# A change to a kernel

A Trainium2 kernel in raw Bass. Each change is traced through the code before it is run; then its result is given, and at the end why.

## The inputs

The reference program's inputs, by name, type and shape:

~~~text
x: float32 [4, 1024, 256]
ctx_1024: float32 [4, 77, 256]
g_xattn: float32 [1]
g_ffn: float32 [1]
L0_xattn_Wq: float32 [256, 256]
L0_xattn_Wk: float32 [256, 256]
L0_xattn_Wv: float32 [256, 256]
L0_xattn_Wo: float32 [256, 256]
L0_xattn_bq: float32 [256]
L0_xattn_bk: float32 [256]
L0_xattn_bv: float32 [256]
L0_xattn_bo: float32 [256]
L0_ffn_Wg: float32 [256, 8]
L0_ffn_W1: float32 [8, 256, 512]
L0_ffn_W2: float32 [8, 512, 256]
~~~

## The kernel

This version passes the check below. Parts that the changes do not touch are left out, as marked.

~~~python
from contextlib import ExitStack
import numpy as np
import concourse.bass as bass
from concourse import mybir
F32 = mybir.dt.float32
F32R = mybir.dt.float32r
BF16 = mybir.dt.bfloat16
I32 = mybir.dt.int32
ALU = mybir.AluOpType
ACT = mybir.ActivationFunctionType
AX = mybir.AxisListType
P = 128
B, S, D = 4, 1024, 256
KEYS = 77
HEADS, DH = 16, 16
E, H = 8, 512
EPS = 1e-5
LOW = -3e38
N = B * S
NT = N // P
DC = D // P
HC = H // P
UNITS = 2 * NT
UH = HEADS // 2
UC = UH * KEYS
QH = UH // 2
QC = QH * KEYS
KC = -(-UC // P)
UPAD = KC * P
WIN = 3
VW = DH + 1
HEAD0 = [min(P * i // KEYS, UH - WIN) for i in range(KC)]
GT = 2
NG = NT // GT
GPB = NG // B
CHOICES = 2
NJ = (CHOICES * N + E * (P - 1)) // P
NJE = NJ + NJ % 2
NC = NT * CHOICES
XBUF = 5
XG = 9
TP = 8
RL = 4
HW = 512
# ... lines 45 to 65 left out
def build(nc, x, ctx_in, g_xattn, g_ffn, wq, wk, wv, wo, bq, bk, bv, bo, wg, w1, w2, consts, out):
    _, at = constants()
    x1_dram = nc.dram_tensor("x1_scratch", (N, D), F32).ap()
    xn2_dram = nc.dram_tensor("xn2_scratch", (N, D), F32).ap()
    y_dram = nc.dram_tensor("y_scratch", (CHOICES * N + NJ * P, D), F32).ap()
# ... lines 71 to 76 left out
    with ctx:
        def sem(name):
            return ctx.enter_context(nc.semaphore(name))
        def place(stack, name, shape, dt=F32):
            return stack.enter_context(nc.sbuf_tensor(name, shape, dt))
        cst = place(ctx, "cst", [P, at["iota"][0]])
        C = lambda name: cst[:, at[name][0]:at[name][1]]
# ... lines 84 to 86 left out
        gates = place(ctx, "gates", [P, 2])
        tg = place(ctx, "tg", [P, 2])
# ... lines 89 to 100 left out
        EW = DC * H
# ... lines 102 to 161 left out
        with ExitStack() as r:
            PART = NT // 2
# ... lines 164 to 186 left out
        with ExitStack() as m:
# ... lines 188 to 199 left out
            CT = 4
        YW = CT * CHOICES * D
        y_in = [w[:, i * YW:(i + 1) * YW].bitcast(F32).rearrange("p (t k d) -> p t k d", k=CHOICES, d=D)
                for w in (w1hi, w1lo) for i in range(E * EW // YW)]
        pair = [ctx.enter_context(nc.psum_tensor(f"pair{i}", [P, 2, HW], F32)) for i in range(4)]
        bank = [pair[i // 2][:, i % 2, :] for i in range(8)]
# ... lines 206 to 208 left out
        d_const, d_ctx, d_wk, d_wv, d_wq, d_wo, d_bk, d_bq, d_bv, d_bo, d_gate = (
            sem("d_" + n) for n in ("const", "ctx", "wk", "wv", "wq", "wo", "bk", "bq", "bv", "bo", "gate"))
# ... lines 211 to 216 left out
        p_init, p_xb, p_wlo = (sem("p_" + n) for n in ("init", "xb", "wlo"))
        p_kblock, p_klo, p_wqo, v_bo, v_bvw, v_ctxT, t_bo, a_wq, a_wo = (
            sem(n) for n in ("p_kblock", "p_klo", "p_wqo", "v_bo", "v_bvw", "v_ctxT", "t_bo", "a_wq", "a_wo"))
        p_own, p_nr1, p_nr2, p_xnT, p_q = (sem("p_" + n) for n in ("own", "nr1", "nr2", "xnT", "q"))
        a_xn, a_xn2, a_xnTf, a_qf = (sem("a_" + n) for n in ("xn", "xn2", "xnTf", "qf"))
        v_bn1, v_bn2, v_max, v_recip, v_ones = (sem("v_" + n) for n in ("bn1", "bn2", "max", "recip", "ones"))
        t_ctx, t_k, t_v = (sem("t_" + n) for n in ("ctx", "k", "v"))
        t_xnT, t_q, t_score, t_probT, t_pv, t_attnT, t_wo, t_xn2T, t_logit = (
            sem("t_" + n) for n in ("xnT", "q", "score", "probT", "pv", "attnT", "wo", "xn2T", "logit"))
        a_tanh, a_ctxT, a_kT, a_khi = (sem("a_" + n) for n in ("tanh", "ctxT", "kT", "khi"))
        a_xnT, a_q, a_exp, a_probT, a_attnT, a_xn2T, a_whi = (
            sem("a_" + n) for n in ("xnT", "q", "exp", "probT", "attnT", "xn2T", "whi"))
        v_init, v_kblock, v_klo, v_vals, v_var1, v_sub, v_attn, v_attnT = (
            sem("v_" + n) for n in ("init", "kblock", "klo", "vals", "var1", "sub", "attn", "attnT"))
# ... lines 231 to 234 left out
        d_cst2 = sem("d_cst2")
        t_rank, t_list = sem("t_rank"), sem("t_list")
        d_x1all = sem("d_x1all")
        d_xg = [sem(f"d_xg{i}") for i in range(XG)]
        d_ys = [sem(f"d_ys{i}") for i in range(2)]
        d_yin = [sem(f"d_yin{i}") for i in range(NT // CT)]
        d_out = sem("d_out")
        t_xgT, t_h, t_hT, t_y = (sem("t_" + n) for n in ("xgT", "h", "hT", "y"))
        a_xgT, a_relu, a_hT, a_y = (sem("a_" + n) for n in ("xgT", "relu", "hT", "y"))
        v_xgT, v_hsq, v_hT, v_out = (sem("v_" + n) for n in ("xgT", "hsq", "hT", "out"))
        SLOTS = range(-9, UNITS + 14)
        UB = UNITS // B
        def tile_at(s, lag):
            t, odd = divmod(s - lag, 2)
            return t if not odd and 0 <= t < NT else None
        def group_at(s, lead):
            g, off = divmod(s + lead, 2 * GT)
            return g if not off and 0 <= g < NG else None
        attnT_tile = lambda s: tile_at(s, 3)
        wo_tile = lambda s: tile_at(s, 4)
        norm2_stats = lambda s: tile_at(s, 5)
        norm2_apply = lambda s: tile_at(s, 6)
        xn2T_tile = lambda s: tile_at(s, 7)
        logit_tile = lambda s: tile_at(s, 8)
        norm1_stats = lambda s: group_at(s, 9)
        norm1_apply = lambda s: group_at(s, 8)
        xnT_group = lambda s: group_at(s, 7)
        q_group = lambda s: group_at(s, 5)
        count_group = lambda s: group_at(s, -14)
        def value_step(s):
            for b in range(B):
                at_slots = [-9, -6, -5, -2, -1] if b == 0 else [UB * b - k for k in (15, 11, 7, 4, 3)]
                if s in at_slots:
                    return b * KC + at_slots.index(s)
        def key_step(s):
            for b in range(B):
                for c in range(DC):
                    if s == (c - 5 if b == 0 else UB * b - 12 + 4 * c):
                        return b, c
        def key_split(s):
            step = key_step(s)
            if step and step[0] == 0:
                return step
            step = key_step(s - 1)
            return step if step and step[0] else None
        def weight_piece(s):
            return s // 8 if s % 8 == 2 and 0 <= s // 8 < E else None
        def unit(u):
            return u if 0 <= u < UNITS else None
        def shared_steps(s):
            steps = (("xn2T", xn2T_tile(s)), ("logit", logit_tile(s)), ("count", count_group(s)),
                     ("attnT", attnT_tile(s)), ("wo", wo_tile(s)), ("xnT", xnT_group(s)), ("q", q_group(s)), ("value", value_step(s)))
            return [step for step in steps if step[1] is not None]
# ... lines 288 to 294 left out
        def route_plan(s):
            plan = []
            for lag, names in ((11, first_steps), (12, second_steps[:4]), (13, second_steps[4:]),
                               (14, [None, None] + place_steps), (17, rank_steps)):
                g = group_at(s, -lag)
                if g is not None:
                    plan += [name and (name, g) for name in names]
            return plan
        route_order = [step for s in SLOTS for step in route_plan(s) if step]
        routed_at = {step: n + 2 for n, step in enumerate(route_order)}
        ROUTED = 1 + len(route_order)
        x1_stores = [GT * len(range(i, NG, XBUF)) for i in range(XBUF)]
        def part_of(w, e):
            return w[:, e * EW:(e + 1) * EW]
        def key_block(b, c):
            return (kT[:, c, b * KEYS:(b + 1) * KEYS].unsqueeze(1).broadcast_to([P, UH, KEYS]),
                    C("kmask").unsqueeze(2).broadcast_to([P, UH, KEYS]))
        def ctx_copies(c):
            return (ctxT[:, c, :, :].rearrange("p b (r k) -> p b r k", k=KEYS),
                    bank[c][:, 0:B * KEYS].rearrange("p (b k) -> p b k", k=KEYS).unsqueeze(2).broadcast_to([P, B, 3, KEYS]))
        block = ctx.enter_context(nc.Block())
        @block.sync
        def _(sp):
            sp.dma_start(cst[:, :], consts[:, 0:at["iota"][0]]).then_inc(d_const, 16)
            sp.dma_start(wk_sb[:, :, :], wk.rearrange("(c p) n -> p c n", p=P)).then_inc(d_wk, 16)
            def load_x(g):
                if g >= XBUF:
                    sp.wait_ge(d_x1[g % XBUF], 16 * GT * (g // XBUF))
                    sp.wait_ge(a_xn2, GT * (g - XBUF + 1))
                sp.dma_start(xs[g % XBUF][:, :, :], x_rows[:, GT * g:GT * g + GT, :]).then_inc(d_x[g % XBUF], 16)
            load_x(0)
            sp.dma_start(wq_sb[:, :, :], wq.rearrange("(c p) n -> p c n", p=P)).then_inc(d_wq, 16)
            load_x(1)
            sp.dma_start(wo_sb[:, :, :], wo.rearrange("(c p) n -> p c n", p=P)).then_inc(d_wo, 16)
            sp.dma_start(wg_sb[:, :, :], wg.rearrange("(c p) n -> p c n", p=P)).then_inc(d_wo, 16)
            for g in range(2, XBUF):
                load_x(g)
            def load_w1(k):
                if k >= 2:
                    sp.wait_ge(p_wlo, k - 1)
                sp.dma_start(raw[k % 2][:, :].rearrange("p (c n) -> p c n", c=DC),
                             w1[k].rearrange("(c p) n -> p c n", p=P)).then_inc(d_raw[k % 2], 16)
            load_w1(0)
            load_w1(1)
            for s in SLOTS:
# ... lines 340 to 343 left out
                if t is not None:
                    sp.wait_ge(v_x1, t + 1)
                    sp.dma_start(x1_rows[:, t, :], xs[t // GT % XBUF][:, t % GT, :]).then_inc(d_x1[t // GT % XBUF], 16)
                t = norm2_apply(s)
                if t is not None:
                    sp.wait_ge(a_xn2, t + 1)
                    sp.dma_start(xn2_dram[t * P:(t + 1) * P, :], xn2[:, :]).then_inc(d_xn2, 16)
                    if t % GT == GT - 1 and t // GT + XBUF < NG:
                        load_x(t // GT + XBUF)
            def load_w2(k):
                if k >= 4:
                    sp.wait_ge(p_w2lo, k - 3)
                sp.dma_start(raw2[k % 4][:, :].rearrange("p (c n) -> p c n", c=HC),
                             w2[k].rearrange("(c p) n -> p c n", p=P)).then_inc(d_raw2[k % 4], 16)
            sp.wait_ge(p_wlo, E)
            for k in range(2):
                load_w2(k)
            sp.wait_ge(v_logit, NT)
            sp.wait_ge(d_xn2, 16 * NT)
            for i in range(XBUF):
                sp.wait_ge(d_x1[i], 16 * x1_stores[i])
            sp.dma_start(cst2[:, :], consts[:, at["iota"][0]:]).then_inc(d_cst2, 16)
            for k in range(2, E):
                load_w2(k)
            sp.wait_ge(p_w2lo, E)
            sp.wait_ge(v_places, 1)
            sp.dma_start(x1_all[:, :, :], x1_rows).then_inc(d_x1all, 16)
            for i in range(2):
                sp.wait_ge(d_ys[i], 16 * len(range(i, NJ, 2)))
            for c in range(NT // CT):
                sp.dma_start(y_in[c], y_rows[:, c * CT:(c + 1) * CT, :, :]).then_inc(d_yin[c], 16)
            for c in range(NT // CT):
                sp.wait_ge(v_out, c + 1)
                sp.dma_start(out_rows[:, c * CT:(c + 1) * CT, :], x1_all[:, c * CT:(c + 1) * CT, :]).then_inc(d_out, 16)
            sp.wait_ge(d_out, 16 * (NT // CT))
        @block.gpsimd
        def _(pool):
            pool.memset(ones[:, :], 1.0).then_inc(p_init, 1)
            pool.memset(half[:, :], -0.5).then_inc(p_init, 1)
            pool.memset(vals[:, :, :, :, :], 0.0).then_inc(p_init, 1)
            for c in range(DC):
                pool.dma_start(bk_sb[:, c:c + 1], bk[c * P:(c + 1) * P].unsqueeze(1)).then_inc(d_bk, 16)
            for c in range(DC):
                pool.dma_start(bq_sb[:, c:c + 1], bq[c * P:(c + 1) * P].unsqueeze(1)).then_inc(d_bq, 16)
            for c in range(DC):
                pool.dma_start(bv_sb[:, c:c + 1], bv[c * P:(c + 1) * P].unsqueeze(1)).then_inc(d_bv, 16)
            pool.dma_start(bo_sb[:, :], bo.partition_broadcast(P)).then_inc(d_bo, 16)
            pool.wait_ge(a_wq, 1)
            pool.tensor_tensor(wqlo[:, :, :], wq_sb[:, :, :], wqhi[:, :, :].bitcast(F32), ALU.subtract).then_inc(p_wqo, 1)
            pool.wait_ge(a_wo, 1)
            pool.tensor_tensor(wolo[:, :, :], wo_sb[:, :, :], wohi[:, :, :].bitcast(F32), ALU.subtract).then_inc(p_wqo, 1)
            pool.wait_ge(p_init, 2)
            own = [0]
            def link(ins):
                own[0] += 1
                ins.then_inc(p_own, 1)
                pool.wait_ge(p_own, own[0])
            def scales(mv, ve, rs, nm, nr, done):
                pool.tensor_scalar(nm, mv[:, :, 0], -1.0, None, ALU.mult)
                link(pool.tensor_scalar(ve, mv[:, :, 1], EPS, None, ALU.add))
                link(pool.tensor_tensor(rs, ve, half[:, 0:ve.shape[1]], ALU.pow))
                pool.tensor_tensor(nr, nm, rs, ALU.mult).then_inc(done, 1)
            for s in SLOTS:
                t = norm2_stats(s)
# ... lines 408 to 417 left out
                if g is not None:
                    pool.wait_ge(a_xn, g + 1)
                    pool.wait_ge(v_bo, 1)
                    bo_b = bo_sb[:, :].unsqueeze(1).broadcast_to([P, GT, D])
                    pool.tensor_tensor(xs[g % XBUF][:, :, :], xs[g % XBUF][:, :, :], bo_b, ALU.add).then_inc(p_xb, 1)
                step = key_split(s)
                if step and step[0]:
                    b, c = step
                    n = DC * (b - 1) + c
                    pool.wait_ge(v_klo, DC)
                    pool.wait_ge(a_khi, DC + n + 1)
                    pool.tensor_tensor(klo[b % 2][:, c, :], kblock[:, :, :].rearrange("p h k -> p (h k)"),
                                       khi[b % 2][:, c, :].bitcast(F32), ALU.subtract).then_inc(p_klo, 1)
                step = key_step(s)
                if step and step[0]:
                    b, c = step
                    pool.wait_ge(p_klo, DC * (b - 1) + c)
                    pool.wait_ge(v_klo, DC)
                    pool.tensor_tensor(kblock[:, :, :], *key_block(b, c), ALU.mult).then_inc(p_kblock, 1)
                g = xnT_group(s - 1)
                if g is not None:
                    pool.wait_ge(a_xnT, g + 1)
                    pool.tensor_tensor(xnTlo[:, :, :], xnT[:, :, :], xnThi[:, :, :].bitcast(F32),
                                       ALU.subtract).then_inc(p_xnT, 1)
                g = q_group(s - 1)
                if g is not None:
                    pool.wait_ge(a_q, g + 1)
                    pool.tensor_tensor(qTlo[g % 2][:, :, :], qT[:, :, :], qThi[g % 2][:, :, :].bitcast(F32),
                                       ALU.subtract).then_inc(p_q, 1)
                k = weight_piece(s)
                if k is not None:
                    pool.wait_ge(a_whi, k + 1)
                    pool.tensor_tensor(part_of(w1lo, k), raw[k % 2][:, :], part_of(w1hi, k).bitcast(F32),
                                       ALU.subtract).then_inc(p_wlo, 1)
            pool.wait_ge(v_logit, NT)
            pool.wait_ge(d_xn2, 16 * NT)
            for i in range(XBUF):
                pool.wait_ge(d_x1[i], 16 * x1_stores[i])
            for k in range(E):
                pool.wait_ge(a_w2hi, k + 1)
                pool.tensor_tensor(part_of(w2lo, k), raw2[k % 4][:, :], part_of(w2hi, k).bitcast(F32),
                                   ALU.subtract).then_inc(p_w2lo, 1)
            pool.wait_ge(v_gather, 1)
            def gather(j):
                if j >= XG:
                    pool.wait_ge(t_xgT, j - XG + 1)
                pool.indirect_dma_start(xg[j % XG][:, :], None, xn2_dram[:, :],
                                        bass.IndirectOffsetOnAxis(ap=gather_at[:, j:j + 1], axis=0)).then_inc(d_xg[j % XG], 16)
# ... lines 466 to 472 left out
                pool.indirect_dma_start(y_dram[:, :], bass.IndirectOffsetOnAxis(ap=scatter_at[:, j:j + 1], axis=0),
                                        y_sb[j % 2][:, :], None).then_inc(d_ys[j % 2], 16)
        @block.scalar
        def _(act):
            act.dma_start(ctx_sb[:, :, :], ctx_in.rearrange("b k d -> k b d")).then_inc(d_ctx, 16)
            act.dma_start(wv_sb[:, :, :], wv.rearrange("(c p) n -> p c n", p=P)).then_inc(d_wv, 16)
            act.dma_start(gates[:, 0:1], g_xattn.partition_broadcast(P)).then_inc(d_gate, 16)
            act.dma_start(gates[:, 1:2], g_ffn.partition_broadcast(P)).then_inc(d_gate, 16)
            act.wait_ge(t_ctx, 1)
            act.activation(*ctx_copies(0), ACT.Copy).then_inc(a_ctxT, 1)
            act.wait_ge(d_wq, 16)
            act.activation(wqhi[:, :, :], wq_sb[:, :, :], ACT.Copy).then_inc(a_wq, 1)
            act.wait_ge(d_bk, 16 * DC)
            for c in range(DC):
                act.wait_ge(t_k, c + 1)
                act.activation(kT[:, c, :], bank[2 + c][:, 0:B * KEYS], ACT.Identity,
                               bias=bk_sb[:, c:c + 1]).then_inc(a_kT, 1)
            act.wait_ge(d_wo, 32)
            act.activation(wohi[:, :, :], wo_sb[:, :, :], ACT.Copy).then_inc(a_wo, 1)
            act.wait_ge(d_gate, 32)
            act.activation(tg[:, :], gates[:, :], ACT.Tanh).then_inc(a_tanh, 1)
            act.wait_ge(d_bq, 16 * DC)
            for s in SLOTS:
                u = unit(s - 1)
                if u is not None:
                    if u >= 2:
                        act.wait_ge(t_pv, u - 1)
                    act.wait_ge(t_probT, 2 * u + 1)
                    act.activation(probT[u % 2][:, 0:3, :].rearrange("p c n -> p (c n)"), t_bank[0][:, 0:3 * P],
                                   ACT.Copy).then_inc(a_probT, 1)
                    act.wait_ge(t_probT, 2 * u + 2)
                    act.activation(probT[u % 2][:, 3:KC, :].rearrange("p c n -> p (c n)"), t_bank[1][:, 0:(KC - 3) * P],
                                   ACT.Copy).then_inc(a_probT, 1)
                g = xnT_group(s - 1)
                if g is not None:
                    act.wait_ge(a_xnTf, g + 1)
                    act.wait_ge(t_q, g)
                    act.activation(xnThi[:, :, :], xnT[:, :, :], ACT.Copy).then_inc(a_xnT, 1)
                g = q_group(s - 1)
                if g is not None:
                    act.wait_ge(a_qf, g + 1)
                    if g >= 2:
                        act.wait_ge(t_score, 2 * GT * (g - 1))
                    act.activation(qThi[g % 2][:, :, :], qT[:, :, :], ACT.Copy).then_inc(a_q, 1)
                t = norm2_apply(s)
                if t is not None:
# ... lines 519 to 521 left out
                    act.activation(xn2[:, :], xs[t // GT % XBUF][:, t % GT, :], ACT.Identity,
                                   bias=nr2[:, 0:1], scale=rs2[:, 0:1]).then_inc(a_xn2, 1)
                t = xn2T_tile(s)
                if t is not None:
                    act.wait_ge(t_xn2T, t + 1)
                    act.wait_ge(t_logit, t)
                    act.activation(xn2T[:, :, :], shared_place["xn2T", t][:, 0:D].rearrange("p (c n) -> p c n", n=P),
                                   ACT.Copy).then_inc(a_xn2T, 1)
                u = unit(s + 1)
                if u is not None:
                    act.wait_ge(v_sub, u + 1)
                    act.activation(prob[u % 2][:, 0:UC], prob[u % 2][:, 0:UC], ACT.Exp,
                                   scale=DH ** -0.5).then_inc(a_exp, 1)
                t = attnT_tile(s)
                if t is not None:
                    act.wait_ge(t_attnT, t + 1)
                    act.wait_ge(t_wo, t)
                    act.activation(attnThi[:, :, :], shared_place["attnT", t][:, 0:D].rearrange("p (c n) -> p c n", n=P),
                                   ACT.Copy).then_inc(a_attnT, 1)
                g = xnT_group(s)
                if g is not None:
                    act.wait_ge(t_xnT, g + 1)
                    act.wait_ge(p_xnT, g)
                    act.activation(xnT[:, :, :].rearrange("p c n -> p (c n)"), shared_place["xnT", g],
                                   ACT.Copy).then_inc(a_xnTf, 1)
                g = q_group(s)
                if g is not None:
                    act.wait_ge(t_q, g + 1)
                    act.wait_ge(p_q, g)
                    for c in range(DC):
                        ins = act.activation(qT[:, c, :], shared_place["q", g][:, c * GT * P:(c + 1) * GT * P],
                                             ACT.Identity, bias=bq_sb[:, c:c + 1])
                    ins.then_inc(a_qf, 1)
                g = norm1_apply(s)
                if g is not None:
# ... lines 557 to 559 left out
                    for i in range(GT):
                        ins = act.activation(xn[:, i, :], xs[g % XBUF][:, i, :], ACT.Identity,
                                             bias=nr1[:, i:i + 1], scale=rs1[:, i:i + 1])
                    ins.then_inc(a_xn, 1)
                step = key_split(s)
                if step:
                    b, c = step
                    n = DC * b + c
                    if b:
                        act.wait_ge(p_kblock, n - DC + 1)
                    else:
                        act.wait_ge(v_kblock, n + 1)
                    act.activation(khi[b % 2][:, c, :], kblock[:, :, :].rearrange("p h k -> p (h k)"),
                                   ACT.Copy).then_inc(a_khi, 1)
                k = weight_piece(s)
                if k is not None:
                    act.wait_ge(d_raw[k % 2], 16 * (k // 2 + 1))
                    act.activation(part_of(w1hi, k), raw[k % 2][:, :], ACT.Copy).then_inc(a_whi, 1)
            for k in range(E):
                act.wait_ge(d_raw2[k % 4], 16 * (k // 4 + 1))
                act.activation(part_of(w2hi, k), raw2[k % 4][:, :], ACT.Copy).then_inc(a_w2hi, 1)
            def store_y(j):
                act.wait_ge(t_y, j + 1)
                if j >= 2:
                    act.wait_ge(d_ys[j % 2], 16 * (j // 2))
                act.activation(y_sb[j % 2][:, :], bank[6 + j % 2][:, 0:D], ACT.Copy).then_inc(a_y, 1)
            for j in range(-3, NJ + 1):
                if j == 3:
# ... lines 588 to 591 left out
                if 0 <= j < NJ:
# ... lines 593 to 595 left out
                    act.activation(hThi[j % 2][:, :, :].rearrange("p c n -> p (c n)"), bank[2 + j % 2][:, :],
                                   ACT.Copy).then_inc(a_hT, 1)
                if j + 3 < NJ:
                    i = j + 3
# ... lines 600 to 602 left out
                    act.activation(xgThi[i % 2][:, :, :].rearrange("p c n -> p (c n)"), bank[4 + i % 2][:, 0:D],
                                   ACT.Copy).then_inc(a_xgT, 1)
                if 0 <= j + 2 < NJ:
                    i = j + 2
                    act.wait_ge(t_h, i + 1)
                    act.wait_ge(v_hsq, i)
                    act.activation(hrelu[:, :], bank[i % 2][:, :], ACT.Relu).then_inc(a_relu, 1)
            store_y(NJ - 1)
        @block.tensor
        def _(pe):
            def three_pass(dst, hi_l, lo_l, hi_r, lo_r, n):
                passes = [(l, r) for l, r in ((hi_l, hi_r), (hi_l, lo_r), (lo_l, hi_r))]
                for k in range(n):
                    for i, (l, r) in enumerate(passes):
                        mm = pe.matmul(dst, l(k), r(k), start=(k == 0 and i == 0), stop=(k == n - 1 and i == 2))
                return mm
# ... lines 619 to 624 left out
                mm.then_inc(t_ctx, 1)
            pe.wait_ge(d_wk, 16)
            pe.wait_ge(a_ctxT, 1)
            pe.wait_ge(v_ctxT, 1)
            for c in range(DC):
                for d in range(DC):
                    mm = pe.matmul(bank[2 + c][:, 0:B * KEYS], wk_sb[:, d, c * P:(c + 1) * P],
                                   ctxT[:, d, :, 0:KEYS], start=(d == 0), stop=(d == DC - 1))
                mm.then_inc(t_k, 1)
            pe.wait_ge(v_bvw, 1)
            pe.wait_ge(d_wo, 32)
            for d in range(DC):
                mm = pe.matmul(bank[6][:, 0:D], bv_wide[:, d, :], wo_sb[:, d, :], start=(d == 0), stop=(d == DC - 1))
            mm.then_inc(t_bo, 1)
            pe.wait_ge(v_bo, 1)
            pe.wait_ge(d_wv, 16)
            shared_n = [0]
            def take_shared():
                if shared_n[0] >= 2:
                    what, n = shared_order[shared_n[0] - 2]
                    if what == "count":
                        pe.wait_ge(v_route, routed_at[f"count{GT - 1}", n])
                    else:
                        pe.wait_ge(drained_by[what], n + 1)
                shared_n[0] += 1
            for s in SLOTS:
                u = unit(s + 2)
# ... lines 652 to 697 left out
                if u is not None:
# ... lines 699 to 701 left out
                    if u % UB == 0:
                        pe.wait_ge(v_vals, (b + 1) * KC)
                        pe.wait_ge(v_ones, 1)
                    for i in range(KC):
                        mm = pe.matmul(v_bank[:, 0:UH * VW], probT[u % 2][:, i, :], vals[:, b, c, i, :],
# ... lines 707 to 716 left out
                if t is not None:
                    take_shared()
                    pe.wait_ge(v_attnT, t + 1)
                    pe.wait_ge(p_wqo, 2)
                    mm = three_pass(shared_place["wo", t][:, 0:D], lambda k: attnThi[:, k, :], lambda k: attnTlo[:, k, :],
                                    lambda k: wohi[:, k, :], lambda k: wolo[:, k, :], DC)
# ... lines 723 to 733 left out
                if g is not None:
                    take_shared()
                    pe.wait_ge(p_xnT, g + 1)
                    pe.wait_ge(p_wqo, 1)
                    for c in range(DC):
                        cs = slice(c * P, (c + 1) * P)
                        mm = three_pass(shared_place["q", g][:, c * GT * P:(c + 1) * GT * P],
                                        lambda k: wqhi[:, k, cs], lambda k: wqlo[:, k, cs],
                                        lambda k: xnThi[:, k, :], lambda k: xnTlo[:, k, :], DC)
                    mm.then_inc(t_q, 1)
                u = unit(s)
                if u is not None:
                    pe.wait_ge(a_exp, u + 1)
                    for i in range(KC):
                        tb = t_bank[i // 3]
                        if i == 3 and u:
                            pe.wait_ge(v_attn, u)
                        mm = pe.transpose(tb[:, (i % 3) * P:(i % 3 + 1) * P], prob[u % 2][:, i * P:(i + 1) * P], ident)
                        if i in (2, KC - 1):
                            mm.then_inc(t_probT, 1)
                n = value_step(s)
                if n is not None:
                    b, i = divmod(n, KC)
                    take_shared()
                    dst = shared_place["value", n][:, 0:2 * WIN * DH].rearrange("p (c n) -> p c n", c=2)
                    at0 = P * i % KEYS
# ... lines 760 to 813 left out
                                    lambda k: w(w2hi, k), lambda k: w(w2lo, k), HC)
                    mm.then_inc(t_y, 1)
        @block.vector
        def _(dve):
            own = [0]
            def link(ins):
                own[0] += 1
                ins.then_inc(v_own, 1)
                dve.wait_ge(v_own, own[0])
            for i in range(2):
                dve.memset(prob[i][:, UC:UPAD], 0.0).then_inc(v_init, 1)
            dve.wait_ge(d_const, 16)
            dve.wait_ge(p_init, 3)
            for i in range(KC):
                heads = vals[:, :, :, i, :].rearrange("p b c (h e) -> p (b c) h e", e=VW)
                ins = dve.tensor_copy(heads[:, :, HEAD0[i]:HEAD0[i] + WIN, DH],
                                      C("vmask")[:, i * WIN:(i + 1) * WIN].unsqueeze(1).broadcast_to([P, 2 * B, WIN]))
            ins.then_inc(v_ones, 1)
            dve.wait_ge(t_ctx, 2)
            dve.tensor_copy(*ctx_copies(1)).then_inc(v_ctxT, 1)
            dve.wait_ge(d_bv, 16 * DC)
            dve.tensor_copy(bv_wide[:, :, :], bv_sb[:, :].unsqueeze(2).broadcast_to([P, DC, P])).then_inc(v_bvw, 1)
            dve.wait_ge(d_bo, 16)
            dve.wait_ge(t_bo, 1)
            dve.wait_ge(a_tanh, 1)
            link(dve.tensor_tensor(bo_sb[:, :], bank[6][:, 0:D], bo_sb[:, :], ALU.add))
            dve.tensor_scalar(bo_sb[:, :], bo_sb[:, :], tg[:, 0:1], None, ALU.mult).then_inc(v_bo, 1)
            def route_step(name, g):
                ts = slice(g * GT, (g + 1) * GT)
                kind, i = (name[:-1], int(name[-1])) if name[-1].isdigit() else (name, 0)
                over_e = lambda a: a.unsqueeze(2).broadcast_to([P, GT, E])
                values = masked[:, :, :] if i else logits[:, ts, :]
                if kind == "best":
                    return dve.tensor_reduce(best[:, i, ts], values, AX.X, ALU.max)
                if kind == "equal":
                    return dve.tensor_tensor(chosen[:, :, :], values, over_e(best[:, i, ts]), ALU.is_equal)
                if kind == "lowest":
                    return dve.tensor_tensor(chosen[:, :, :], chosen[:, :, :],
                                             C("lowest").unsqueeze(1).broadcast_to([P, GT, E]), ALU.mult)
                if kind == "key":
                    return dve.tensor_reduce(key[:, :], chosen[:, :, :], AX.X, ALU.max)
                if kind == "pick":
                    return dve.tensor_tensor(pick[:, i, ts, :], chosen[:, :, :], over_e(key[:, :]), ALU.is_equal)
                if kind == "masked":
                    return dve.scalar_tensor_tensor(out=masked[:, :, :], in0=pick[:, 0, ts, :], scalar=LOW,
                                                    in1=logits[:, ts, :], op0=ALU.mult, op1=ALU.add)
                if kind == "both":
                    dve.wait_ge(t_rank, g)
                    return dve.tensor_tensor(both[:, :, :], pick[:, 0, ts, :], pick[:, 1, ts, :], ALU.add)
                counts = shared_place["count", g][:, 0:2 * GT * E].rearrange("p (i t e) -> p i t e", i=2, e=E)
                if kind == "place":
                    dve.wait_ge(t_rank, g + 1)
                    return dve.tensor_tensor(place_te[:, i, :], counts[:, 0, i, :], count[:, :], ALU.add)
                if kind == "count":
                    return dve.tensor_tensor(count[:, :], counts[:, 1, i, :], count[:, :], ALU.add)
                if kind == "placed":
                    return dve.tensor_tensor(placed[:, :, :, :], pick[:, :, ts, :], place_te[:, :, :].unsqueeze(1)
                                             .broadcast_to([P, CHOICES, GT, E]), ALU.mult)
                if kind == "rank":
                    return dve.tensor_reduce(rank[:, :, ts], placed[:, :, :, :], AX.X, ALU.add)
            dve.memset(count[:, :], 0.0).then_inc(v_route, 1)
            for s in SLOTS:
                plan = route_plan(s)
                def route_one():
                    if plan and plan[0]:
                        dve.wait_ge(v_route, routed_at[plan[0]] - 1)
                        route_step(*plan[0]).then_inc(v_route, 1)
                    if plan:
                        plan.pop(0)
                u1 = unit(s + 1)
                if u1 is not None:
                    dve.wait_ge(t_score, u1 + 1)
                    dve.wait_ge(v_sub, u1)
                    scores = pair[u1 % 2][:, :, 0:QC].rearrange("p j (h k) -> p j h k", k=KEYS)
                    dve.tensor_reduce(rowmax[:, :].rearrange("p (j h) -> p j h", j=2), scores, AX.X,
# ... lines 889 to 894 left out
                if u1 is not None:
# ... lines 896 to 898 left out
                    dve.tensor_tensor(prob[u1 % 2][:, 0:UC].rearrange("p (j h k) -> p j h k", j=2, k=KEYS), scores,
                                      rowmax[:, :].rearrange("p (j h) -> p j h", j=2).unsqueeze(3)
                                      .broadcast_to([P, 2, QH, KEYS]), ALU.subtract).then_inc(v_sub, 1)
                if t2 is not None:
                    dve.wait_ge(v_bn2, t2 + 1)
# ... lines 904 to 911 left out
                if u is not None:
# ... lines 913 to 915 left out
                    pv = v_bank[:, 0:UH * VW].rearrange("p (h e) -> p h e", e=VW)
                    dve.reciprocal(recip[:, :], pv[:, :, DH]).then_inc(v_recip, 1)
                route_one()
                g = norm1_stats(s)
                if g is not None:
# ... lines 921 to 923 left out
                    for i in range(GT):
                        ins = dve.bn_stats(st1[:, i, :], xs[g % XBUF][:, i, :])
                    ins.then_inc(v_bn1, 1)
                if u is not None:
                    dve.wait_ge(v_recip, u + 1)
                    if c == 0 and t:
                        dve.wait_ge(t_attnT, t)
                    dve.tensor_tensor(attn[:, c * P:(c + 1) * P].rearrange("p (h e) -> p h e", e=DH),
                                      pv[:, :, 0:DH], recip[:, :].unsqueeze(2).broadcast_to([P, UH, DH]),
                                      ALU.mult).then_inc(v_attn, 1)
                route_one()
                t = attnT_tile(s)
                if t is not None:
                    dve.wait_ge(a_attnT, t + 1)
                    dve.tensor_tensor(attnTlo[:, :, :], shared_place["attnT", t][:, 0:D].rearrange("p (c n) -> p c n", n=P),
                                      attnThi[:, :, :].bitcast(F32), ALU.subtract).then_inc(v_attnT, 1)
                if g is not None:
                    dve.wait_ge(v_bn1, g + 1)
                    for i in range(GT):
                        ins = dve.bn_aggr(mv1[:, i, :], st1[:, i, :])
                    ins.then_inc(v_var1, 1)
                t = wo_tile(s)
                if t is not None:
# ... lines 947 to 949 left out
                    dve.scalar_tensor_tensor(out=x1, in0=shared_place["wo", t][:, 0:D], scalar=tg[:, 0:1], in1=x1,
                                             op0=ALU.mult, op1=ALU.add).then_inc(v_x1, 1)
                n = value_step(s)
                if n is not None:
# ... lines 954 to 957 left out
                    dve.tensor_tensor(heads[:, :, HEAD0[i]:HEAD0[i] + WIN, 0:DH],
                                      shared_place["value", n][:, 0:2 * WIN * DH].rearrange("p (c w e) -> p c w e", c=2, e=DH),
                                      mask.unsqueeze(1).unsqueeze(3).broadcast_to([P, 2, WIN, DH]), ALU.mult).then_inc(v_vals, 1)
                route_one()
                step = key_step(s)
                if step and step[0] == 0:
                    c = step[1]
                    dve.wait_ge(a_kT, c + 1)
                    dve.wait_ge(v_klo, c)
                    dve.tensor_tensor(kblock[:, :, :], *key_block(0, c), ALU.mult).then_inc(v_kblock, 1)
                    dve.wait_ge(a_khi, c + 1)
                    dve.tensor_tensor(klo[0][:, c, :], kblock[:, :, :].rearrange("p h k -> p (h k)"),
                                      khi[0][:, c, :].bitcast(F32), ALU.subtract).then_inc(v_klo, 1)
                while plan:
                    route_one()
# ... lines 973 to 980 left out
            dve.wait_ge(d_cst2, 16)
            def step(ins):
                own[0] += 1
                ins.then_inc(v_own, 1)
                return own[0]
            def rows_of_part(q):
                if q >= 2:
                    dve.wait_ge(t_list, q - 1)
                dve.tensor_tensor(onehot_row[q % 2][:, :, :],
                                  row_i[:, q * PART:(q + 1) * PART].unsqueeze(2).broadcast_to([P, PART, P]),
                                  C2("iota").unsqueeze(1).broadcast_to([P, PART, P]), ALU.is_equal)
# ... lines 992 to 1014 left out
            def hits_of_part(q):
                if q >= 2:
                    dve.wait_ge(v_tile, (q - 1) * PART // TP)
                return step(dve.tensor_tensor(
                    hit[q % 2][:, :, :], tile_of[:, q * PART:(q + 1) * PART].unsqueeze(2).broadcast_to([P, PART, NJE]),
                    C2("iota")[:, 0:NJE].unsqueeze(1).broadcast_to([P, PART, NJE]), ALU.is_equal))
            made = [hits_of_part(0), hits_of_part(1)]
            for q in range(NC // PART):
# ... lines 1023 to 1026 left out
                for i in range(0, PART, TP):
                    t = (q * PART + i) % NT
                    dve.tensor_tensor(onehot_tile[q % 2][:, i:i + TP, :], hit[q % 2][:, i:i + TP, :],
                                      C2("token")[:, t:t + TP].unsqueeze(2).broadcast_to([P, TP, NJE]),
                                      ALU.mult).then_inc(v_tile, 1)
            dve.wait_ge(t_list, NC // PART)
            dve.tensor_scalar(second[:, :], bank[3][:, 0:NJ], 0.0, None, ALU.is_gt)
            link(dve.tensor_copy(code0[:, :], bank[2][:, 0:NJ]))
            tt(code[:, :], code0[:, :], bank[3][:, 0:NJ], ALU.add)
            dve.tensor_scalar(gather_at[:, :], code[:, :], -1.0, 0.0, ALU.add, ALU.max).then_inc(v_gather, 1)
            dve.tensor_scalar(empty[:, :], code[:, :], 0.0, None, ALU.is_equal)
            link(dve.scalar_tensor_tensor(out=yrow[:, :], in0=code[:, :], scalar=float(CHOICES), in1=second[:, :],
                                          op0=ALU.mult, op1=ALU.add))
            tt(empty[:, :], empty[:, :], C2("spare"), ALU.mult)
            dve.scalar_tensor_tensor(out=scatter_at[:, :], in0=yrow[:, :], scalar=-float(CHOICES), in1=empty[:, :],
                                     op0=ALU.add, op1=ALU.add).then_inc(v_lists, 1)
            tt(ended[:, :, :], bounds[0:1, 0:E - 1].unsqueeze(1).broadcast_to([1, NJ, E - 1]),
               C2("iota")[0:1, 0:NJ].unsqueeze(2).broadcast_to([1, NJ, E - 1]), ALU.is_le)
            link(dve.tensor_reduce(ended_n[:, :], ended[:, :, :], AX.X, ALU.add))
            dve.tensor_scalar(expert_at[:, :], ended_n[:, :], float(EW), None, ALU.mult).then_inc(v_places, 1)
            over_e = lambda a: a.unsqueeze(2).broadcast_to([P, NT, E])
            def exp_sum():
                dve.wait_ge(a_prob8, 1)
                return dve.tensor_reduce(total[:, :], weight8[:, :, :], AX.X, ALU.add)
# ... lines 1051 to 1063 left out
            for j in range(-3, NJ):
                if 0 <= j:
                    dve.wait_ge(a_hT, j + 1)
                    dve.tensor_tensor(hTlo[j % 2][:, :, :].rearrange("p c n -> p (c n)"), bank[2 + j % 2][:, :],
                                      hThi[j % 2][:, :, :].rearrange("p c n -> p (c n)").bitcast(F32),
                                      ALU.subtract).then_inc(v_hT, 1)
                if j + 3 < NJ:
                    i = j + 3
                    dve.wait_ge(a_xgT, i + 1)
                    dve.tensor_tensor(xgTlo[i % 2][:, :, :].rearrange("p c n -> p (c n)"), bank[4 + i % 2][:, 0:D],
                                      xgThi[i % 2][:, :, :].rearrange("p c n -> p (c n)").bitcast(F32),
                                      ALU.subtract).then_inc(v_xgT, 1)
                if 0 <= j + 2 < NJ:
                    i = j + 2
                    dve.wait_ge(a_relu, i + 1)
                    if i >= 2:
                        dve.wait_ge(t_hT, i - 1)
                    dve.tensor_tensor(hsq[i % 2][:, :], bank[i % 2][:, :], hrelu[:, :], ALU.mult).then_inc(v_hsq, 1)
                if j in weigh:
                    dve.wait_ge(v_route, ROUTED + sorted(weigh).index(j))
# ... lines 1084 to 1097 left out
_INS = ["x", "ctx_1024", "g_xattn", "g_ffn", "L0_xattn_Wq", "L0_xattn_Wk", "L0_xattn_Wv", "L0_xattn_Wo",
        "L0_xattn_bq", "L0_xattn_bk", "L0_xattn_bv", "L0_xattn_bo", "L0_ffn_Wg", "L0_ffn_W1", "L0_ffn_W2"]
def kernel(**inputs):
# ... lines 1101 to 1106 left out
    for name in _INS:
        a = _np.ascontiguousarray(inputs[name])
        arrays[f"in_{name}"] = a
        args.append(nc.dram_tensor(f"in_{name}", a.shape, _mybir.dt.from_np(a.dtype), kind="ExternalInput").ap())
    table = constants()[0]
    arrays["in_constants"] = table
    args.append(nc.dram_tensor("in_constants", table.shape, _mybir.dt.float32, kind="ExternalInput").ap())
    args.append(nc.dram_tensor("out", (B, S, D), _mybir.dt.float32, kind="ExternalOutput").ap())
# ... lines 1115 to 1118 left out
~~~

## The check

Each version is built for the chip and then run in the instruction-level simulator with its race detector on. The run must end, and the outputs must be finite and agree with the reference within bounds. A version can fail by a data race, a semaphore race, a deadlock, NaN or inf, wrong values, a read of memory that it has not written, or a refusal by the build. The simulator fills memory that was never written with NaN and refuses most reads of bytes that still belong to an earlier tile.

## Change 1, to the kernel above

~~~diff
--- before.py
+++ after.py
@@ -244,6 +244,7 @@
         v_xgT, v_hsq, v_hT, v_out = (sem("v_" + n) for n in ("xgT", "hsq", "hT", "out"))
         SLOTS = range(-9, UNITS + 14)
         UB = UNITS // B
+        EARLY = SLOTS[0] + 1
         def tile_at(s, lag):
             t, odd = divmod(s - lag, 2)
             return t if not odd and 0 <= t < NT else None
@@ -263,13 +264,13 @@
         count_group = lambda s: group_at(s, -14)
         def value_step(s):
             for b in range(B):
-                at_slots = [-9, -6, -5, -2, -1] if b == 0 else [UB * b - k for k in (15, 11, 7, 4, 3)]
+                at_slots = [-7, -6, -4, -2, -1] if b == 0 else [UB * b - k for k in (15, 11, 7, 4, 3)]
                 if s in at_slots:
                     return b * KC + at_slots.index(s)
         def key_step(s):
             for b in range(B):
                 for c in range(DC):
-                    if s == (c - 5 if b == 0 else UB * b - 12 + 4 * c):
+                    if s == (c - 7 if b == 0 else UB * b - 12 + 4 * c):
                         return b, c
         def key_split(s):
             step = key_step(s)
@@ -323,7 +324,10 @@
                     sp.wait_ge(a_xn2, GT * (g - XBUF + 1))
                 sp.dma_start(xs[g % XBUF][:, :, :], x_rows[:, GT * g:GT * g + GT, :]).then_inc(d_x[g % XBUF], 16)
             load_x(0)
+            sp.dma_start(bo_sb[:, :], bo.partition_broadcast(P)).then_inc(d_bo, 16)
             sp.dma_start(wq_sb[:, :, :], wq.rearrange("(c p) n -> p c n", p=P)).then_inc(d_wq, 16)
+            for c in range(DC):
+                sp.dma_start(bq_sb[:, c:c + 1], bq[c * P:(c + 1) * P].unsqueeze(1)).then_inc(d_bq, 16)
             load_x(1)
             sp.dma_start(wo_sb[:, :, :], wo.rearrange("(c p) n -> p c n", p=P)).then_inc(d_wo, 16)
             sp.dma_start(wg_sb[:, :, :], wg.rearrange("(c p) n -> p c n", p=P)).then_inc(d_wo, 16)
@@ -380,18 +384,13 @@
         def _(pool):
             pool.memset(ones[:, :], 1.0).then_inc(p_init, 1)
             pool.memset(half[:, :], -0.5).then_inc(p_init, 1)
-            pool.memset(vals[:, :, :, :, :], 0.0).then_inc(p_init, 1)
             for c in range(DC):
                 pool.dma_start(bk_sb[:, c:c + 1], bk[c * P:(c + 1) * P].unsqueeze(1)).then_inc(d_bk, 16)
             for c in range(DC):
-                pool.dma_start(bq_sb[:, c:c + 1], bq[c * P:(c + 1) * P].unsqueeze(1)).then_inc(d_bq, 16)
-            for c in range(DC):
                 pool.dma_start(bv_sb[:, c:c + 1], bv[c * P:(c + 1) * P].unsqueeze(1)).then_inc(d_bv, 16)
-            pool.dma_start(bo_sb[:, :], bo.partition_broadcast(P)).then_inc(d_bo, 16)
+            pool.memset(vals[:, :, :, :, :], 0.0).then_inc(p_init, 1)
             pool.wait_ge(a_wq, 1)
             pool.tensor_tensor(wqlo[:, :, :], wq_sb[:, :, :], wqhi[:, :, :].bitcast(F32), ALU.subtract).then_inc(p_wqo, 1)
-            pool.wait_ge(a_wo, 1)
-            pool.tensor_tensor(wolo[:, :, :], wo_sb[:, :, :], wohi[:, :, :].bitcast(F32), ALU.subtract).then_inc(p_wqo, 1)
             pool.wait_ge(p_init, 2)
             own = [0]
             def link(ins):
@@ -434,6 +433,9 @@
                     pool.wait_ge(p_klo, DC * (b - 1) + c)
                     pool.wait_ge(v_klo, DC)
                     pool.tensor_tensor(kblock[:, :, :], *key_block(b, c), ALU.mult).then_inc(p_kblock, 1)
+                if s == EARLY:
+                    pool.wait_ge(a_wo, 1)
+                    pool.tensor_tensor(wolo[:, :, :], wo_sb[:, :, :], wohi[:, :, :].bitcast(F32), ALU.subtract).then_inc(p_wqo, 1)
                 g = xnT_group(s - 1)
                 if g is not None:
                     pool.wait_ge(a_xnT, g + 1)
@@ -482,15 +484,6 @@
             act.activation(*ctx_copies(0), ACT.Copy).then_inc(a_ctxT, 1)
             act.wait_ge(d_wq, 16)
             act.activation(wqhi[:, :, :], wq_sb[:, :, :], ACT.Copy).then_inc(a_wq, 1)
-            act.wait_ge(d_bk, 16 * DC)
-            for c in range(DC):
-                act.wait_ge(t_k, c + 1)
-                act.activation(kT[:, c, :], bank[2 + c][:, 0:B * KEYS], ACT.Identity,
-                               bias=bk_sb[:, c:c + 1]).then_inc(a_kT, 1)
-            act.wait_ge(d_wo, 32)
-            act.activation(wohi[:, :, :], wo_sb[:, :, :], ACT.Copy).then_inc(a_wo, 1)
-            act.wait_ge(d_gate, 32)
-            act.activation(tg[:, :], gates[:, :], ACT.Tanh).then_inc(a_tanh, 1)
             act.wait_ge(d_bq, 16 * DC)
             for s in SLOTS:
                 u = unit(s - 1)
@@ -571,6 +564,16 @@
                         act.wait_ge(v_kblock, n + 1)
                     act.activation(khi[b % 2][:, c, :], kblock[:, :, :].rearrange("p h k -> p (h k)"),
                                    ACT.Copy).then_inc(a_khi, 1)
+                if s == EARLY:
+                    act.wait_ge(d_bk, 16 * DC)
+                    for c in range(DC):
+                        act.wait_ge(t_k, c + 1)
+                        act.activation(kT[:, c, :], bank[2 + c][:, 0:B * KEYS], ACT.Identity,
+                                       bias=bk_sb[:, c:c + 1]).then_inc(a_kT, 1)
+                    act.wait_ge(d_wo, 32)
+                    act.activation(wohi[:, :, :], wo_sb[:, :, :], ACT.Copy).then_inc(a_wo, 1)
+                    act.wait_ge(d_gate, 32)
+                    act.activation(tg[:, :], gates[:, :], ACT.Tanh).then_inc(a_tanh, 1)
                 k = weight_piece(s)
                 if k is not None:
                     act.wait_ge(d_raw[k % 2], 16 * (k // 2 + 1))
@@ -634,9 +637,8 @@
             pe.wait_ge(v_bvw, 1)
             pe.wait_ge(d_wo, 32)
             for d in range(DC):
-                mm = pe.matmul(bank[6][:, 0:D], bv_wide[:, d, :], wo_sb[:, d, :], start=(d == 0), stop=(d == DC - 1))
+                mm = pe.matmul(bank[4][:, 0:D], bv_wide[:, d, :], wo_sb[:, d, :], start=(d == 0), stop=(d == DC - 1))
             mm.then_inc(t_bo, 1)
-            pe.wait_ge(v_bo, 1)
             pe.wait_ge(d_wv, 16)
             shared_n = [0]
             def take_shared():
@@ -744,6 +746,8 @@
                 u = unit(s)
                 if u is not None:
                     pe.wait_ge(a_exp, u + 1)
+                    if u == 0:
+                        pe.wait_ge(v_bo, 1)
                     for i in range(KC):
                         tb = t_bank[i // 3]
                         if i == 3 and u:
@@ -823,21 +827,10 @@
             for i in range(2):
                 dve.memset(prob[i][:, UC:UPAD], 0.0).then_inc(v_init, 1)
             dve.wait_ge(d_const, 16)
-            dve.wait_ge(p_init, 3)
-            for i in range(KC):
-                heads = vals[:, :, :, i, :].rearrange("p b c (h e) -> p (b c) h e", e=VW)
-                ins = dve.tensor_copy(heads[:, :, HEAD0[i]:HEAD0[i] + WIN, DH],
-                                      C("vmask")[:, i * WIN:(i + 1) * WIN].unsqueeze(1).broadcast_to([P, 2 * B, WIN]))
-            ins.then_inc(v_ones, 1)
             dve.wait_ge(t_ctx, 2)
             dve.tensor_copy(*ctx_copies(1)).then_inc(v_ctxT, 1)
             dve.wait_ge(d_bv, 16 * DC)
             dve.tensor_copy(bv_wide[:, :, :], bv_sb[:, :].unsqueeze(2).broadcast_to([P, DC, P])).then_inc(v_bvw, 1)
-            dve.wait_ge(d_bo, 16)
-            dve.wait_ge(t_bo, 1)
-            dve.wait_ge(a_tanh, 1)
-            link(dve.tensor_tensor(bo_sb[:, :], bank[6][:, 0:D], bo_sb[:, :], ALU.add))
-            dve.tensor_scalar(bo_sb[:, :], bo_sb[:, :], tg[:, 0:1], None, ALU.mult).then_inc(v_bo, 1)
             def route_step(name, g):
                 ts = slice(g * GT, (g + 1) * GT)
                 kind, i = (name[:-1], int(name[-1])) if name[-1].isdigit() else (name, 0)
@@ -873,6 +866,19 @@
                     return dve.tensor_reduce(rank[:, :, ts], placed[:, :, :, :], AX.X, ALU.add)
             dve.memset(count[:, :], 0.0).then_inc(v_route, 1)
             for s in SLOTS:
+                if s == EARLY:
+                    dve.wait_ge(d_bo, 16)
+                    dve.wait_ge(t_bo, 1)
+                    dve.wait_ge(a_tanh, 1)
+                    link(dve.tensor_tensor(bo_sb[:, :], bank[4][:, 0:D], bo_sb[:, :], ALU.add))
+                    dve.tensor_scalar(bo_sb[:, :], bo_sb[:, :], tg[:, 0:1], None, ALU.mult).then_inc(v_bo, 1)
+                if s == EARLY:
+                    dve.wait_ge(p_init, 3)
+                    for i in range(KC):
+                        heads = vals[:, :, :, i, :].rearrange("p b c (h e) -> p (b c) h e", e=VW)
+                        ins = dve.tensor_copy(heads[:, :, HEAD0[i]:HEAD0[i] + WIN, DH],
+                                              C("vmask")[:, i * WIN:(i + 1) * WIN].unsqueeze(1).broadcast_to([P, 2 * B, WIN]))
+                    ins.then_inc(v_ones, 1)
                 plan = route_plan(s)
                 def route_one():
                     if plan and plan[0]:
~~~

### Trace

1. The diff, hunk by hunk.
- `EARLY = SLOTS[0] + 1`, which is -8.
- `value_step`, b = 0: slots [-9,-6,-5,-2,-1] become [-7,-6,-4,-2,-1]. Touches the shared PSUM places, `t_v`, `v_vals`.
- `key_step`, b = 0: slots -5,-4 become -7,-6. Touches `kblock`, `khi[0]`, `klo[0]`, `v_kblock`, `a_khi`, `v_klo`.
- sync: gains the loads of `bo_sb` (`d_bo`) and `bq_sb` (`d_bq`).
- gpsimd preamble: loses those loads and `wolo`; the `vals` memset follows the DMAs.
- gpsimd loop: `wolo` at slot -8 (`a_wo`, `p_wqo`).
- scalar: `kT`, `wohi` and `tg` move from the preamble to the end of slot -8.
- tensor: the bo product goes to `bank[4]` instead of `bank[6]`; the wait on `v_bo` moves to u == 0, before the transposes.
- vector: the ones column of `vals` and the `bo_sb` work move to the start of slot -8.

2. Does the new slot order break the two-place ring of `take_shared`? The printed `shared_steps` puts xnT, then q, then value within a slot, the order of the PE code. The early sequence is xnT0 (-7), value0 (-7), value1 (-6), q0 (-5), value2 (-4), xnT1 (-3), value3 (-2), q1 (-1), value4 (-1). Entries 0 and 1 wait on nothing. value1 waits for xnT0's drain, q0 for value0, value2 for value1, xnT1 for q0, value3 for value2, q1 for xnT1, value4 for value3. Every drain is issued in the same or an earlier slot of its engine. The values still occur as n = 0..4 in order, so the cumulative `v_vals` thresholds keep their meaning. Readers look places up through `shared_place`, whose construction is left out.

3. Can slot -8 lock up? ACT at -8 first does `norm1_apply` for g = 0, whose inputs come from DVE and Pool norm work of slot -9. DVE has no early block at -9, so `v_bn1` and `v_var1` reach 1. Pool reaches slot -9 after `a_wq` 1, which stays in the ACT preamble. ACT's `d_bq` wait for 32 is met by SP, whose first loads have no waits. ACT then waits `d_bk` 32, `t_k` 1 and 2, `d_wo` 32 and `d_gate` 32. PE gives `t_k` in its preamble from `a_ctxT` and `v_ctxT`, both still in preambles. This chain never asks Pool for anything after slot -9, so `a_tanh` becomes 1.

4. DVE at -8 waits `d_bo` 16, `t_bo` 1, `a_tanh` 1. `t_bo` needs `v_bvw` (DVE preamble) and `d_wo` 32. `v_bo` follows. Next is `p_init` 3, given by Pool's `vals` memset before its loop, which waits on no DVE work. Pool's xs addition waits `a_xn` 1 and `v_bo` 1, both given. Its new `wolo` waits `a_wo` 1, incremented by ACT before Tanh. No cycle is present.

5. Slots -7 and -6 by hand. DVE at -7 handles value0, then waits `a_kT` 1 and writes `kblock`, raising `v_kblock` to 1, then waits `a_khi` 1. ACT at -7 copies xnT0 (needs `t_xnT` 1), then key_split (0,0) waits `v_kblock` 1. PE issues value0 after xnT0 without a drain wait, so DVE is not held. At -6, value1 needs xnT0's drain, already issued by ACT at -7 ahead of its key copy. DVE then uses `a_kT` 2 and `v_klo` 1; ACT uses `v_kblock` 2. key_split(-5) gets key_step(-6) with b = 0 and returns None, so no step repeats. Thresholds `c+1` and `n+1` agree for both c.

6. Does anything touch bank 4 before DVE has read it? Which banks `t_bank`, `v_bank` and the shared places take is partly left out. The arithmetic narrows it: scores own banks 0 to 3; `t_bank[0]` takes 384 columns, `t_bank[1]` 256, and `v_bank` 136. The `v_attn` wait before i == 3 fits `v_bank` sharing `t_bank[1]`'s bank. Two transpose banks and two shared banks fill 4 to 7. The old use of bank 6 held PE on `v_bo` before any shared step, which suits 6 and 7 as shared. Bank 4 then has its first later write at u = 0, i = 0, directly after the new `pe.wait_ge(v_bo, 1)`. ACT reads `t_bank[0]` only after `t_probT`. The Trainium skill's PSUM page requires two engines not to meet in one bank and quadrant; `t_bo` orders PE to DVE, and `v_bo` orders DVE back to PE.

7. What else did the removed early PE wait carry? It covered ACT's reads of banks 2 and 3 into `kT`. Scores for u = 1 write `pair[1]` at slot -1. Before that PE took q0's place chain: xnT1 waits on q0's drain by ACT at slot -5, after the `kT` copies of slot -8. Banks 0 and 1 were freed by `a_ctxT` and `v_ctxT`, waited in the PE preamble. The `prob` padding memsets precede `v_bo` on DVE, and PE waits for `v_bo` before transposing it. `wohi` and `wolo` are guarded by `p_wqo` 2, first needed at slot 4.

8. `vals`: is the zero fill ordered before both writers? `p_init` 3 is awaited by DVE at -8, and the first value write is at -7 on the same engine. The ones columns and the value columns 0:DH are disjoint. PE waits `v_ones` 1 before the first pv. `half` is still guarded by `p_init` 2, since it is the second of three Pool increments. `ones` serves only later count work, as far as printed, well past `v_ones`.

9. `p_wqo`: q0 needs 1, supplied by `wqlo`; no second increment comes before it. `link` on DVE takes `own` from 0 to 1 in slot -8; slot -9 prints no link, and the counts follow program order anyway.

10. New SP loads: fp32 to fp32, no cast or accumulate, into SBUF. The Trainium skill's DMA page allows plain copies from SP. The two `d_bq` loads share a semaphore, but the only wait is for the full 32. `bo_sb` is written by one DMA, awaited at 16 by DVE before its read and write; Pool reads it after `v_bo`. Loop names reused inside slot -8 (`c`, `i`, `ins`, `heads`) have no printed reader across the block.

11. Forecast: no fault follows from the printed lines. The riskiest access is the bo product in bank 4, closed by the `v_bo` wait at u == 0. What remains is the unseen place assignment and possible aliasing. The version is expected to pass.

Verdict before the run: it passes the check (chance of passing: 88 in 100).

### Result

The version passed the check.

## Why change 1 passed

A near version failed with a data race:

~~~text
RaceCondition: Single-core race (core 0)
WRITE(vals) without proper synchronization with prior op WRITE(vals) which is Pool instruction #11, but this WRITE is only synchronized with Pool instructions through #4.
Prior Instruction I-299 :  PL Memset out=[dt.float32@vals_set:[[5440, 128], [1, 5440]]] mode=Const constant=0  update:S[p_init]++1
Current Instruction I-11155 : DVE TensorTensor wait:S[t_v]>=1 out=[dt.float32@vals_set:[[5440, 128], [680, 2], [17, 3], [1, 16]]] in=[dt.float32@pair3_set:[[1024, 128], [1, 96]], dt.float32@cst_set+264:[[287, 128], [0, 2], [1, 3], [0, 16]]] op=AluOpType.mult  update:S[v_vals]++1
~~~

From that version to this one:

~~~diff
--- before.py
+++ after.py
@@ -265,5 +265,5 @@
         def value_step(s):
             for b in range(B):
-                at_slots = [-9, -6, -5, -2, -1] if b == 0 else [UB * b - k for k in (15, 11, 7, 4, 3)]
+                at_slots = [-7, -6, -4, -2, -1] if b == 0 else [UB * b - k for k in (15, 11, 7, 4, 3)]
                 if s in at_slots:
                     return b * KC + at_slots.index(s)
@@ -271,5 +271,5 @@
             for b in range(B):
                 for c in range(DC):
-                    if s == (c - 5 if b == 0 else UB * b - 12 + 4 * c):
+                    if s == (c - 7 if b == 0 else UB * b - 12 + 4 * c):
                         return b, c
         def key_split(s):
~~~

The easiest place to break was the zero fill of `vals`. `pool.memset(vals[:, :, :, :, :], 0.0)` now comes after the Pool loads, and DVE's `dve.wait_ge(p_init, 3)` has left the preamble for `if s == EARLY:`, slot -8. In the kernel before the change, that preamble wait stood ahead of every slot, so value work at -9 was safe. Now only work from slot -8 onward is covered. The new list `[-7, -6, -4, -2, -1]` puts the first value write at -7, behind the wait on the same queue.

The near version kept `[-9, -6, -5, -2, -1]`. Its DVE TensorTensor I-11155, waiting only `t_v` >= 1 and updating `v_vals`, is the value product at -9. It wrote `vals` without being ordered after Pool Memset I-299, whose `p_init` increment DVE had not yet awaited. The message names exactly this pair. The two versions differ only in the value and key slots, and the racing write belongs to the value step.

The rule comes from the code and the message: a wait does not order what its engine issued before it. Another moved guard, `pe.wait_ge(v_bo, 1)` at `u == 0`, protects bank 4. That bank's later users are set in left-out lines.

On a chip. No chip run of this version is shown, and a pass in the simulator leaves that open.

The trace in hindsight. The forecast was right. Step 8 decided it: `p_init` 3 at slot -8, first value write at -7. Steps 3 to 5 followed the waits of slots -8 to -6 and found no cycle. Step 6 inferred the homes of `t_bank`, `v_bank` and the shared places from widths and the old wait, because their assignment is left out. The near message shows a value product read from `pair3_set`, which agrees with shared places in banks 6 and 7, and the pass settles for the checker that bank 4 is clean. Steps 2 and 7 also rested on the left-out `drained_by` and `shared_place`. Step 11's doubt about aliasing is settled for the simulator only.

To carry over. When a wait moves from a preamble into a slot of a software-pipelined loop, list every step on that engine that touches the guarded buffer and check that its first slot is not earlier than the wait's slot and, in the same slot, that it is issued after the wait.
